# A change to a kernel

A Trainium2 kernel in raw Bass. Each change is traced through the code before it is run; then its result is given, and at the end why.

## The inputs

From the reference program:

~~~python
kernel_name = 'mk_seq_preln_d2_jaxref_r8_393f93'
~~~

The reference program's inputs, by name, type and shape:

~~~text
L0_attn_x: float32 [16, 512, 128]
L0_attn_w_dw: float32 [128, 3]
L0_attn_w_pw: float32 [128, 128]
L0_attn_w_qkv: float32 [384, 128]
L0_attn_w_o: float32 [128, 128]
L0_attn_w_gate: float32 [128, 128]
L0_attn_b_gate: float32 [128]
L0_attn_ln_g: float32 [128]
L0_attn_ln_b: float32 [128]
L0_attn_w_moe_gate: float32 [4, 128]
L0_attn_w1: float32 [4, 512, 128]
L0_attn_b1: float32 [4, 512]
L0_attn_w2: float32 [4, 128, 512]
L0_attn_b2: float32 [4, 128]
L0_ffn_gate_w: float32 [8, 128]
L0_ffn_expert_w1: float32 [8, 128, 256]
L0_ffn_expert_w2: float32 [8, 256, 128]
L0_ffn_ln_gamma: float32 [128]
L0_ffn_ln_beta: float32 [128]
L1_attn_Wq: float32 [128, 128]
L1_attn_Wk: float32 [128, 128]
L1_attn_Wv: float32 [128, 128]
L1_ffn_wr: float32 [128, 8]
L1_ffn_br: float32 [8]
L1_ffn_w1: float32 [8, 128, 512]
L1_ffn_b1: float32 [8, 512]
L1_ffn_w2: float32 [8, 512, 128]
L1_ffn_b2: float32 [8, 128]
~~~

## The kernel

This version passes the check below. Parts that the changes do not touch are left out, as marked.

~~~python
from contextlib import ExitStack
from dataclasses import dataclass
import numpy as np
import concourse.bass as bass
from concourse import mybir
F32 = mybir.dt.float32
F32R = mybir.dt.float32r
BF16 = mybir.dt.bfloat16
I32 = mybir.dt.int32
U32 = mybir.dt.uint32
ALU = mybir.AluOpType
ACT = mybir.ActivationFunctionType
AX = mybir.AxisListType
P = 128
BATCHES = 16
SEQ = 512
CT = SEQ // P
TOKENS = BATCHES * SEQ
TILES = TOKENS // P
HEADS, HD = 16, 8
MOE = 4
MOE_CHUNKS = 512 // P
EXPERTS = 8
LN_EPS = 1e-5
ROW = (132, 260)
COL_TV = 128
COL_X, COL_ID = 128, 257
SLOT = 256
REGION = TOKENS + SLOT
NSLOT = 40
DEPTH = 8
# ... lines 32 to 42 left out
WCOLS = {}
# ... lines 44 to 53 left out
NW = _columns()
CCOLS = {}
def _const_columns():
    at = 0
    for name, n in [("ident", P), ("cos", SEQ), ("sin", SEQ), ("tri", P), ("block", P),
                    ("heads", HEADS), ("before", P), ("ids", TILES), ("iota", EXPERTS),
# ... lines 60 to 62 left out
    return at
NCONST = _const_columns()
# ... lines 65 to 71 stand in the diff
    with ExitStack() as ctx:
        def sb(name, shape, dt=F32):
            return ctx.enter_context(nc.sbuf_tensor(name, shape, dt))
        X = sb("X", [P, TILES, P])
        W = sb("W", [P, NW])
        C = sb("C", [P, NCONST])
        before = sb("before", [P, P], BF16)
        ones = sb("ones", [P, P], BF16)
        minus_half = sb("minus_half", [P, CT])
        eps = sb("eps", [P, CT])
        scratch = sb("scratch", [P, 2])
# ... lines 83 to 87 left out
        PS = ctx.enter_context(nc.psum_tensor("PS", [P, 8, 512], F32))
        def w(name):
            a, b = WCOLS[name]
            return W[:, a:b]
        def c(name):
            a, b = CCOLS[name]
            return C[:, a:b]
        scattered = [[ctx.enter_context(nc.semaphore(f"scattered{layer}_{u}")) for u in range(2)] for layer in range(2)]
        stored = [[ctx.enter_context(nc.semaphore(f"stored{layer}_{u}")) for u in range(DEPTH)] for layer in range(2)]
        shared = dict(nc=nc, X=X, w=w, c=c, PS=PS, before=before, ones=ones,
                      minus_half=minus_half, eps=eps, scratch=scratch)
        slots = dict(slot_row=slot_row, slot_expert=slot_expert, where=where)
        with ExitStack() as front, ExitStack() as sems:
            H = front.enter_context(nc.sbuf_tensor("H", [P, TOKENS], F32))
# ... lines 102 to 109 stand in the diff
            routed(0, sems=sems, rows=rows_dram[0], weights=wr0, dest=mid_dram, stored=stored[0], **slots, **shared)
            softmax_attention(sems=sems, mid=mid_dram, rows=rows_dram[1], scattered=scattered[1], **slots, **shared)
            routed(1, sems=sems, rows=rows_dram[1], weights=wr1, dest=out, stored=stored[1], **slots, **shared)
def clear_semaphores(nc):
    nc.all_engine_barrier(sem_only=True)
    used = sorted(nc.released_uncleared_semaphores)
    nc.gpsimd.sem_clear(range(used[0], used[-1] + 1))
    nc.all_engine_barrier(sem_only=True)
def after_previous(eng, sem, b, per=1):
    if not (isinstance(b, int) and b == 0):
        eng.wait_ge(sem, b * per)
# ... lines 121 to 128 stand in the diff
        def sem(name):
            return sems.enter_context(nc.semaphore("a_" + name))
        st = sb("st", [P, CT, 6])
# ... lines 132 to 138 stand in the diff
        x1T = sb("x1T", [P, 2, SEQ])
        delta = sb("delta", [P, 2, SEQ])
# ... lines 141 to 145 left out
        vm = sb("vm", [P, 2, CT, 4, P])
# ... lines 147 to 152 left out
        state = sb("state", [P, CT - 1, P])
        den = sb("den", [P, 2, CT * HEADS])
# ... lines 155 to 162 stand in the diff
        scale2 = sb("scale2", [P, 2, CT])
        sb2 = sb("sb2", [P, 2, SEQ])
# ... lines 165 to 193 stand in the diff
        block = ctx.enter_context(nc.Block(no_gpsimd_drain=True))
        ident = c("ident")
        COPIES = 16 * 8
        def diagonal(t, u, tile):
            base = t[:, u, tile, 0, 0:1]
            ap = [list(base.ap[0]), [P + HD, 4], [4 * HD, 4], [1, HD]]
            return bass.AP(tensor=base.tensor, offset=base.offset, ap=ap)
# ... lines 201 to 210 stand in the diff
            steps(None, 0, 0, None, None, None)
            steps(None, 1, 1, 0, None, None)
# ... lines 213 to 216 left out
            with eng.Fori(0, (BATCHES - 6) // 2) as i:
# ... lines 218 to 220 left out
            steps(BATCHES - 2, 0, None, BATCHES - 1, BATCHES - 3, BATCHES - 4)
            steps(BATCHES - 1, 1, None, None, BATCHES - 2, BATCHES - 3)
            steps(None, 0, None, None, BATCHES - 1, BATCHES - 2)
        @block.sync
# ... lines 225 to 243 stand in the diff
                    for j in range(4):
                        for o in range(2):
                            to = 32 * j + HD // 2 * o
                            sp.dma_start(dst[to:to + HD // 2, u, :, :],
# ... lines 248 to 262 stand in the diff
            sp.wait_ge(x_in, 16 * BATCHES)
# ... lines 264 to 292 stand in the diff
                nc.gpsimd.tensor_tensor(x2c[:, :], x2c[:, :], sb2[:, 0, :], ALU.mult).then_inc(scaled, 1)
            def shift_z(b):
                pool.wait_ge(scaled, b + 1)
                nc.gpsimd.tensor_tensor(x2c[:, :], x2c[:, :], sb2[:, 1, :], ALU.add).then_inc(z_ready, 1)
            def mask_last(b, t):
                pool.wait_ge(raw_ready, 4 * b + t + 1)
# ... lines 299 to 304 stand in the diff
                    pool.wait_ge(gate_psum, c_ + 1)
                nc.gpsimd.tensor_tensor(delta[:, 1 - u, 1:], x1T[:, 1 - u, 1:], x1T[:, 1 - u, 0:SEQ - 1],
                                        ALU.subtract).then_inc(delta_ready, 1)
            def sum_rotated(f, n):
                pool.wait_ge(qk_read, 2 * f + n + 1)
                nc.gpsimd.tensor_tensor(rot[:, n, 0, :], rot[:, n, 0, :], rot[:, n, 1, :], ALU.add).then_inc(rot_summed, 1)
            def weigh_keys(f, u):
                pool.wait_ge(kp_ready, f + 1)
                after_previous(pool, den_psum, f)
# ... lines 314 to 320 stand in the diff
                    sum_rotated(f, 1)
                if b is not None:
# ... lines 323 to 338 stand in the diff
                    weigh_keys(f, u)
                if b is not None:
                    mask_last(b, 3)
            stages(pool, steps)
# ... lines 343 to 362 stand in the diff
            def values(b, u):
                pe.wait_ge(qk_read, 2 * b + 2)
                for t in range(CT):
                    mm = nc.tensor.matmul(PS[:, 0, t * P:(t + 1) * P], x1T[:, u, t * P:(t + 1) * P],
# ... lines 367 to 400 left out
            def weigh(b, u, t):
# ... lines 402 to 407 left out
                for j in range(4):
# ... lines 409 to 412 left out
                    for g in range(4):
                        mm = nc.tensor.matmul(PS[32 * g:32 * g + 32, 5, t * P:(t + 1) * P],
                                              vm[:, u, t, j, 32 * g:32 * g + 32],
# ... lines 416 to 418 left out
            def denominators(b):
                pe.wait_ge(prod_ready, b + 1)
                pe.wait_ge(state_ready, 3 * b + 1)
                for t in range(CT):
# ... lines 423 to 435 stand in the diff
                pe.wait_ge(attn_ready, b + 1)
                pe.wait_ge(th_ready, b + 1)
                nc.tensor.matmul(PS[:, 7, :], w("o"), attn[:, :], start=True, stop=True).then_inc(wo_psum, 1)
            def turn_x2(b):
                pe.wait_ge(x2_step, 2 * b + 2)
                for t in range(CT):
                    tokens = x2T[:, t * P:(t + 1) * P] if final(b) else x2T[:, :].rearrange("d (p t) -> d t p", t=CT)[:, t, :]
                    mm = nc.tensor.transpose(PS[:, 7, t * P:(t + 1) * P], tokens, ident)
                mm.then_inc(x2_psum, 1)
            def turn_z(b):
                pe.wait_ge(zn_ready, 1)
# ... lines 447 to 457 stand in the diff
                mm.then_inc(lg_psum, 1)
            def steps(b, u, n, f, c_, e_):
# ... lines 460 to 469 left out
                if b is not None:
                    update_state(b, u, 0)
# ... lines 472 to 497 stand in the diff
                    project(n, u, "k", 1)
# ... lines 499 to 520 stand in the diff
                nc.scalar.activation(x2c[:, :], x2T[:, :], ACT.Copy).then_inc(x2_copied, 1)
            def spread_scale2_out(b):
                act.wait_ge(shift2_ready, b + 1)
                after_previous(act, sb2_in, b, 16)
                act.dma_start(z_dram.rearrange("s (p t) -> p s t", p=P), scale2[:, :, :]).then_inc(scale2_out, 16)
            def spread_scale2_in(b):
                act.wait_ge(scale2_out, 16 * b + 16)
                after_previous(act, z_ready, b)
                act.dma_start(sb2[:, :, :], z_dram.unsqueeze(0).to_broadcast([P, 2, SEQ])).then_inc(sb2_in, 16)
            def normalise_last():
                act.wait_ge(shift2_ready, BATCHES)
                act.wait_ge(lg_psum, BATCHES - 1)
                for t in range(CT):
                    ins = nc.scalar.activation(z[:, t, :], PS[:, 7, t * P:(t + 1) * P], ACT.Identity,
                                               bias=scale2[:, 1, t:t + 1], scale=scale2[:, 0, t:t + 1])
                ins.then_inc(zn_ready, 1)
            def copy_v(b, u):
# ... lines 538 to 541 left out
                for t in range(CT):
                    src = PS[:, 0, t * P:(t + 1) * P].rearrange("p (g j m) -> p j g m", j=4, m=HD)
                    ins = nc.scalar.activation(diagonal(vm, u, t), src, ACT.Copy)
# ... lines 545 to 549 left out
            def raw_scores(b, t):
# ... lines 551 to 555 left out
                nc.scalar.activation(am[:, 3, :], PS[:, 4, :], ACT.Copy).then_inc(raw_ready, 1)
            def copy_k(b):
                act.wait_ge(kT_psum, b + 1)
                nc.scalar.activation(ktok[:, :, :].rearrange("p c d -> p (c d)"), PS[:, 6, P:CT * P],
                                     ACT.Copy).then_inc(ktok_ready, 1)
# ... lines 561 to 567 stand in the diff
                act.dma_start(den_dram.rearrange("h t p -> (h t) p"), denT[CT * HEADS:, :]).then_inc(den_out, 16)
            def spread_den_in(b):
                act.wait_ge(den_out, 16 * b + 16)
                after_previous(act, wo_psum, b)
                src = den_dram.rearrange("h t p -> h (t p)").unsqueeze(1).to_broadcast([HEADS, HD, SEQ])
# ... lines 573 to 578 stand in the diff
                after_previous(act, lg_psum, b)
                nc.scalar.activation(h[:, :], x2c[:, :], ACT.Identity, bias=w("ln_b"), scale=w("ln_g"))
                nc.scalar.activation(columns(H, b), x2c[:, :], ACT.Identity, bias=w("ln_b"), scale=w("ln_g")).then_inc(H_ready, 1)
            def scale_last():
                act.wait_ge(zT_psum, 1)
                nc.scalar.activation(h[:, :], PS[:, 7, :], ACT.Identity, bias=w("ln_b"), scale=w("ln_g"))
                nc.scalar.activation(columns(H, BATCHES - 1), PS[:, 7, :], ACT.Identity, bias=w("ln_b"),
                                     scale=w("ln_g")).then_inc(H_ready, 1)
# ... lines 587 to 591 left out
            def steps(b, u, n, f, c_, e_):
# ... lines 593 to 597 left out
                    exps(f, 0)
                if b is not None:
# ... lines 600 to 622 stand in the diff
                    raw_scores(b, 3)
                if e_ is not None:
                    copy_logits(e_, c_)
                if final(c_):
                    normalise_last()
                    scale_last()
                    copy_logits(c_, None)
# ... lines 630 to 654 stand in the diff
                for t in range(CT):
                    ins = nc.vector.bn_aggr(mv[:, t, :], st[:, t, :])
                ins.then_inc(ln1_stats, 1)
            def rotate(b, n):
                after_previous(dve, phi_ready, b, 2)
                dve.wait_ge(qk_psum, 2 * b + n + 1)
                nc.vector.tensor_tensor(rot[:, n, 0, :], PS[:, 1 - n, :], c("cos"), ALU.mult)
                for o in range(2):
                    at, to = slice(64 * o, 64 * o + 64), slice(64 - 64 * o, 128 - 64 * o)
                    ins = nc.vector.tensor_tensor(rot[to, n, 1, :], PS[at, 1 - n, :], c("sin")[at], ALU.mult)
# ... lines 665 to 677 left out
                nc.vector.tensor_tensor(state[:, t, :], PS[:, 6, 0:P], c("block"), ALU.mult).then_inc(state_ready, 1)
# ... lines 679 to 684 left out
            def mask_scores(b, t):
                for j in range(3):
# ... lines 687 to 691 left out
                    nc.vector.tensor_tensor(am[:, j, :].rearrange("p (g q) -> p g q", g=4),
                                            PS[:, 1 + j, :].rearrange("p (g q) -> p g q", g=4),
                                            c("tri").unsqueeze(1).to_broadcast([P, 4, P]), ALU.mult).then_inc(am_ready, 1)
            def divide(b):
                dve.wait_ge(am_used, 16 * b + 16)
                dve.wait_ge(rdT_in, 16 * b + 16)
                nc.vector.tensor_tensor(attn[:, :], PS[:, 5, :], rdT[:, :], ALU.mult).then_inc(attn_ready, 1)
            def close(b):
# ... lines 700 to 706 stand in the diff
                nc.vector.tensor_tensor(x2T[:, :], x2T[:, :], x1c[:, :], ALU.add).then_inc(x2_step, 1)
            def stats2(b):
                dve.wait_ge(x2_psum, b + 1)
                after_previous(dve, shift2_ready, b)
                for t in range(CT):
                    nc.vector.bn_stats(st2[:, t, :], PS[:, 7, t * P:(t + 1) * P]).then_inc(ln2, 1)
                wait_apart(dve, nc, ln2, CT * b + CT, scratch)
                for t in range(CT):
                    ins = nc.vector.bn_aggr(mv2[:, t, :], st2[:, t, :])
                ins.then_inc(ln2_stats, 1)
            def residual2(b):
# ... lines 718 to 728 stand in the diff
                    divide(c_)
# ... lines 730 to 750 left out
                if f is not None:
# ... lines 752 to 757 stand in the diff
        def sb(name, shape, dt=F32):
            return ctx.enter_context(nc.sbuf_tensor("m_" + name, shape, dt))
        def sem(name):
            return sems.enter_context(nc.semaphore("m_" + name))
# ... lines 762 to 767 left out
        carrier = sb("carrier", [P, CT])
# ... lines 769 to 786 left out
        block = ctx.enter_context(nc.Block(no_gpsimd_drain=True))
        ident = c("ident")
# ... lines 789 to 831 left out
        def _(sp):
            for q in range(MOE):
                sp.dma_start(raw2[:, q * SEQ:(q + 1) * SEQ], w2t[:, q * SEQ:(q + 1) * SEQ]).then_inc(w2_in[q], 16)
            sp.wait_ge(gT_ready, 1)
            sp.dma_start(gates_dram.rearrange("(h e) t p -> (e t) h p", h=2), gT[:, :, :]).then_inc(gates_out, 16)
            sp.wait_ge(gates_out, 16)
            def one(b, v, p, r, tp, tr):
                if b is not None:
                    if isinstance(b, int) and b == 1:
                        sp.wait_ge(w_split, 2 * MOE)
                    if not isinstance(b, int) or b >= 2:
                        sp.wait_ge(oe_ready, MOE * (b + (-1)))
                    src = gates_dram[:, bass.ds(b * CT, CT), :].rearrange("e t p -> e (t p)").unsqueeze(0)
                    sp.dma_start(gb[v][:, :, :], src.to_broadcast([P, MOE, SEQ])).then_inc(gb_in[v], 16)
            over_batches(sp, one)
            routing.sp_padding(sp)
        @block.gpsimd
        def _(pool):
            routing.pool_begin(pool)
            def sums(b, e, v):
                acc = oe[:, total_of(v), :]
                if e == 1:
                    pool.wait_ge(oe_ready, MOE * b + 1)
                    nc.gpsimd.tensor_tensor(carrier[:, :], minus_half[:, :], minus_half[:, :], ALU.mult).then_inc(carried, 1)
                    nc.gpsimd.tensor_tensor(acc, acc, XT[:, bass.ds(b * SEQ, SEQ)], ALU.add).then_inc(with_x, 1)
                    pool.wait_ge(with_x, b + 1)
                pool.wait_ge(oe_ready, MOE * b + e + 1)
                if e > 1:
                    pool.wait_ge(summed, 3 * b + e - 1)
                nc.gpsimd.tensor_tensor(acc, acc, oe[:, e, :], ALU.add).then_inc(summed, 1)
            def one(b, v, p, r, tp, tr):
                if p is not None:
                    sums(p, 2, 1 - v)
                    sums(p, 3, 1 - v)
                route(routing.pool_inverse_deviation, pool, p, 1 - v, tp)
                if b is not None:
                    sums(b, 1, v)
                route(routing.pool_scatter, pool, r, v, tr)
            over_batches(pool, one)
            routing.pool_end(pool)
# ... lines 872 to 1062 left out
        self.layer, self.nc, self.X, self.c, self.before, self.ones = layer, nc, X, c, before, ones
        self.minus_half, self.eps, self.scratch, self.rows = minus_half, eps, scratch, rows
# ... lines 1065 to 1068 left out
        self.bias = w("br1")
        self.bank = PS[:, bank, :]
        def sb(name, shape, dt=F32):
            return ctx.enter_context(nc.sbuf_tensor(f"r{layer}_" + name, shape, dt))
        def sem(name):
            return sems.enter_context(nc.semaphore(f"r{layer}_" + name))
        self.st = sb("st", [P, CT, 6])
        self.mv = sb("mv", [P, CT, 2])
        self.ve = sb("ve", [P, CT])
        self.rstd = sb("rstd", [P, CT])
# ... lines 1079 to 1088 left out
        self.shift = sb("shift", [P, CT])
# ... lines 1090 to 1110 left out
        self.xn_ready = sem("xn_ready")
# ... lines 1112 to 1313 left out
            mm = nc.tensor.transpose(self.bank[:, t * P:(t + 1) * P], self.row[:, u, t, 0:P], self.c("ident"))
# ... lines 1315 to 1372 left out
        def sb(name, shape, dt=F32):
            return ctx.enter_context(nc.sbuf_tensor(f"f{layer}_" + name, shape, dt))
        def sem(name):
            return sems.enter_context(nc.semaphore(f"f{layer}_" + name))
# ... lines 1377 to 1383 left out
        mv = sb("mv", [P, 2, 2, 2])
        ve = sb("ve", [P, 2, 2])
        rstd = sb("rstd", [P, 2, 2])
# ... lines 1387 to 1391 left out
        weights_in = [sem(f"weights_in{u}") for u in range(DEPTH)]
# ... lines 1393 to 1397 left out
        block = ctx.enter_context(nc.Block(no_gpsimd_drain=True))
        ident = c("ident")
# ... lines 1400 to 1408 left out
        def since(s, n):
            return not isinstance(s, int) or s >= n
# ... lines 1411 to 1413 left out
        def _(sp):
            def load(s, u):
                r = sp.value_load(slot_row[0:1, bass.ds(s, 1)], min_val=0, max_val=ROWS - SLOT)
                e = sp.value_load(slot_expert[0:1, bass.ds(s, 1)], min_val=0, max_val=EXPERTS - 1)
                if since(s, DEPTH):
                    sp.wait_ge(res_ready, s - (DEPTH - 1))
                sp.dma_start(row[:, u, :, :], rows[bass.ds(r, SLOT), :].rearrange("(p a) r -> p a r", a=2)).then_inc(rows_in[u], 16)
                sp.dma_start(wt[:, u, :], weights[bass.ds(e, 1), :, :].rearrange("o p n -> (o p) n")).then_inc(weights_in[u], 16)
            def store_pair(s, u):
                sp.wait_ge(res_ready, s + 2)
                sp.dma_start(dest[s * SLOT:(s + 2) * SLOT, :].rearrange("(n p a) d -> p n a d", n=2, a=2),
                             res[:, u:u + 2, :, :]).then_inc(stored[u + 1], 16)
            if layer:
                over_slots(sp, lambda s, u, turn: load(s, u))
            else:
                for s in range(NSLOT):
                    load(s, s % DEPTH)
                    if s >= DEPTH and s % 2:
                        store_pair(s - DEPTH - 1, (s - 1) % DEPTH)
                for u in range(0, DEPTH, 2):
                    store_pair(NSLOT - DEPTH + u, u)
                for u in range(1, DEPTH, 2):
                    sp.wait_ge(stored[u], 16 * NSLOT // DEPTH)
        @block.gpsimd
        def _(pool):
            def inverse_deviation(s, v):
                pool.wait_ge(mv_ready, s + 1)
                nc.gpsimd.tensor_tensor(ve[:, v, :], mv[:, v, :, 1], eps[:, 0:2], ALU.add).then_inc(ve_done, 1)
                pool.wait_ge(ve_done, s + 1)
                nc.gpsimd.tensor_tensor(rstd[:, v, :], ve[:, v, :], minus_half[:, 0:2], ALU.pow).then_inc(rstd_ready, 1)
# ... lines 1444 to 1603 left out
def softmax_attention(nc, sems, X, w, c, PS, before, ones, minus_half, eps, scratch, mid, rows, slot_row, slot_expert, where, scattered):
    with ExitStack() as ctx:
        def sb(name, shape, dt=F32):
            return ctx.enter_context(nc.sbuf_tensor("s_" + name, shape, dt))
        def sem(name):
            return sems.enter_context(nc.semaphore("s_" + name))
        qk = sb("qk", [P, P])
        st = sb("st", [P, CT, 6])
        mv = sb("mv", [P, CT, 2])
        ve = sb("ve", [P, CT])
        rstd = sb("rstd", [P, CT])
        xn = sb("xn", [P, CT, P])
# ... lines 1616 to 1630 left out
        xn_ready = sem("xn_ready"); xT_psum = sem("xT_psum"); xT_ready = sem("xT_ready")
# ... lines 1632 to 1635 left out
        block = ctx.enter_context(nc.Block(no_gpsimd_drain=True))
        ident = c("ident")
        routing = Routing(1, ctx, nc, sems, X, w, c, PS, before, ones, minus_half, eps, scratch, rows, slot_row, slot_expert, where,
                          bank=7, scattered=scattered, x_ready=x_ready)
        OUT = (6, 1)
# ... lines 1641 to 1658 left out
        def _(sp):
            routing.sp_padding(sp)
        @block.gpsimd
        def _(pool):
            def inverse_deviation(b):
                pool.wait_ge(ln_stats, b + 1)
                nc.gpsimd.tensor_tensor(ve[:, :], mv[:, :, 1], eps[:, 0:CT], ALU.add).then_inc(ve_done, 1)
                pool.wait_ge(ve_done, b + 1)
                nc.gpsimd.tensor_tensor(rstd[:, :], ve[:, :], minus_half[:, :], ALU.pow).then_inc(rstd_ready, 1)
# ... lines 1668 to 1695 left out
            def turn_xn(b):
                pe.wait_ge(xn_ready, b + 1)
                after_previous(pe, v_ready, b)
                for t in range(CT):
                    mm = nc.tensor.transpose(PS[:, 0, t * P:(t + 1) * P], xn[:, t, :], ident)
                mm.then_inc(xT_psum, 1)
# ... lines 1702 to 1708 left out
                    mm = nc.tensor.matmul(PS[:, 0, t * P:(t + 1) * P], xT[:, u, t * P:(t + 1) * P], w("v1"),
                                          start=True, stop=True)
# ... lines 1711 to 1819 left out
            def normalise(b):
                dve.wait_ge(rstd_ready, b + 1)
                after_previous(dve, xT_psum, b)
                for t in range(CT):
                    xt = X[:, bass.ds(b * CT + t, 1), :].rearrange("p o d -> p (o d)")
                    ins = nc.vector.tensor_scalar(xn[:, t, :], xt, mv[:, t, 0:1], rstd[:, t:t + 1],
                                                  ALU.subtract, ALU.mult)
                ins.then_inc(xn_ready, 1)
# ... lines 1828 to 1898 left out
    wsmall = np.concatenate([t[n] for n in WCOLS], axis=1)
    w1t = i["L0_attn_w1"].transpose(2, 0, 1).reshape(P, MOE * 512)
# ... lines 1901 to 1921 left out
~~~

## The check

Each version is built for the chip and then run in the instruction-level simulator with its race detector on. The run must end, and the outputs must be finite and agree with the reference within bounds. A version can fail by a data race, a semaphore race, a deadlock, NaN or inf, wrong values, a read of memory that it has not written, or a refusal by the build. The simulator fills memory that was never written with NaN and refuses most reads of bytes that still belong to an earlier tile.

## Change 1, to the kernel above

~~~diff
--- before.py
+++ after.py
@@ -65,7 +65,6 @@
 def program(nc, x, xt, wsmall, consts, w1t, w2t, wr0, wr1, out):
     rows_dram = [nc.dram_tensor(f"rows{i}", (ROWS, ROW[i]), F32, kind="Internal").ap() for i in range(2)]
     gates_dram = nc.dram_tensor("gates", (MOE, TILES, P), F32, kind="Internal").ap()
-    rstd_dram = nc.dram_tensor("rstd_rows", (SEQ,), F32, kind="Internal").ap()
     z_dram = nc.dram_tensor("z_rows", (2, SEQ), F32, kind="Internal").ap()
     den_dram = nc.dram_tensor("den_rows", (HEADS, CT, P), F32, kind="Internal").ap()
     mid_dram = nc.dram_tensor("mid", (NSLOT * SLOT, P), F32, kind="Internal").ap()
@@ -102,8 +101,8 @@
             LG = front.enter_context(nc.sbuf_tensor("LG", [P, TILES * MOE], F32))
             raw1 = front.enter_context(nc.sbuf_tensor("raw1", [P, MOE * 512], F32))
             w1_in = [sems.enter_context(nc.semaphore(f"w1_in{q}")) for q in range(MOE)]
-            attention_front(sems=sems, x=x, xt=xt, wsmall=wsmall, consts=consts, W=W, C=C, rstd_dram=rstd_dram, z_dram=z_dram,
-                            den_dram=den_dram, H=H, LG=LG, raw1=raw1, w1_in=w1_in, w1t=w1t, **shared)
+            setup(sems=sems, wsmall=wsmall, consts=consts, W=W, C=C, **shared)
+            attention_front(sems=sems, x=x, xt=xt, z_dram=z_dram, den_dram=den_dram, H=H, LG=LG, raw1=raw1, w1_in=w1_in, w1t=w1t, **shared)
             mixture(sems=sems, H=H, LG=LG, raw1=raw1, w1_in=w1_in, gates_dram=gates_dram, w2t=w2t, rows=rows_dram[0], scattered=scattered[0], **slots, **shared)
         clear_semaphores(nc)
         with ExitStack() as sems:
@@ -121,8 +120,30 @@
 def wait_apart(dve, nc, sem, value, scratch):
     dve.wait_ge(sem, value)
     nc.vector.memset(scratch[:, 0:1], 0.0)
-def attention_front(nc, sems, X, w, c, PS, before, ones, minus_half, eps, scratch, H, LG, raw1, w1_in, w1t, x, xt, wsmall, consts, W, C,
-                    rstd_dram, z_dram, den_dram):
+def setup(nc, sems, wsmall, consts, W, C, X, w, c, PS, before, ones, minus_half, eps, scratch):
+    with ExitStack() as ctx:
+        sem = lambda n: sems.enter_context(nc.semaphore(n))
+        weights_in, consts_in, made = sem("weights_in"), sem("consts_in"), sem("made")
+        block = ctx.enter_context(nc.Block(no_gpsimd_drain=True))
+        @block.sync
+        def _(sp):
+            sp.dma_start(W[:, :], wsmall).then_inc(weights_in, 16)
+            sp.dma_start(C[:, :], consts).then_inc(consts_in, 16)
+            sp.wait_ge(weights_in, 16)
+            sp.wait_ge(consts_in, 16)
+        @block.vector
+        def _(dve):
+            nc.vector.memset(ones[:, :], 1.0)
+            nc.vector.memset(minus_half[:, :], -0.5)
+            nc.vector.memset(eps[:, :], LN_EPS)
+            nc.vector.memset(scratch[:, 1:2], 0.0)
+            dve.wait_ge(consts_in, 16)
+            nc.vector.tensor_copy(before[:, :], c("before"))
+            dve.wait_ge(weights_in, 16)
+            nc.vector.tensor_scalar(w("b_gate"), w("b_gate"), 0.5, None, ALU.mult)
+            nc.vector.tensor_scalar(w("o"), w("o"), 0.5, None, ALU.mult)
+            nc.vector.tensor_scalar(w("v1"), w("v1"), float(P) ** -0.5, None, ALU.mult).then_inc(made, 1)
+def attention_front(nc, sems, X, w, c, PS, before, ones, minus_half, eps, scratch, H, LG, raw1, w1_in, w1t, x, xt, z_dram, den_dram):
     with ExitStack() as ctx:
         def sb(name, shape, dt=F32):
             return ctx.enter_context(nc.sbuf_tensor(name, shape, dt))
@@ -132,7 +153,9 @@
         mv = sb("mv", [P, CT, 2])
         ve = sb("ve", [P, CT])
         rstd = sb("rstd", [P, CT])
-        rb = sb("rb", [P, SEQ])
+        shift = sb("shift", [P, CT])
+        xn = sb("xn", [P, CT, P])
+        carrier = sb("carrier", [P, CT])
         x1c = sb("x1c", [P, SEQ])
         xnT = sb("xnT", [P, SEQ + 2])
         taps = sb("taps", [P, 3, P])
@@ -155,8 +178,9 @@
         denT = sb("denT", [P, P])
         rdT = sb("rdT", [P, SEQ])
         attn = rdT
-        th = sb("th", [P, SEQ])
+        centre = state[:, 0, :]
         x2T = sb("x2T", [P, SEQ])
+        th = x2T
         st2 = sb("st2", [P, CT, 6])
         mv2 = sb("mv2", [P, CT, 2])
         ve2 = sb("ve2", [P, CT])
@@ -165,29 +189,27 @@
         x2c = sb("x2c", [P, SEQ])
         h = sb("h", [P, SEQ])
         z = h[:, :].rearrange("p (c d) -> p c d", c=CT)
-        minus_one = sb("minus_one", [P, CT]); negated2 = sb("negated2", [P, CT])
-        centre = state[:, 0, :]
-        weights_in = sem("weights_in"); consts_in = sem("consts_in"); made = sem("made")
-        x_in = sem("x_in"); xt_in = sem("xt_in"); xnT_in = sem("xnT_in"); zeroed = sem("zeroed"); act_const = sem("act_const")
+        minus_one = sb("minus_one", [P, CT]); negated = sb("negated", [P, CT]); negated2 = sb("negated2", [P, CT])
+        x_in = sem("x_in"); xt_in = sem("xt_in"); zeroed = sem("zeroed"); act_const = sem("act_const")
         ln1 = sem("ln1"); ln1_stats = sem("ln1_stats"); ve1_done = sem("ve1_done"); rstd1_ready = sem("rstd1_ready")
-        rstd_out = sem("rstd_out"); rb_in = sem("rb_in"); xn_ready = sem("xn_ready")
-        centre_ready = sem("centre_ready"); centred_psum = sem("centred_psum")
+        xn_ready = sem("xn_ready"); xnT_psum = sem("xnT_psum"); xnT_ready = sem("xnT_ready")
+        centre_ready = sem("centre_ready"); centred_psum = sem("centred_psum"); router_ready = sem("router_ready")
         taps_made = sem("taps_made"); pw_psum = sem("pw_psum"); x1_ready = sem("x1_ready")
         delta_ready = sem("delta_ready")
         qk_psum = sem("qk_psum"); qk_read = sem("qk_read"); rot_summed = sem("rot_summed"); exp_ready = sem("exp_ready")
         phi_ready = sem("phi_ready"); v_psum = sem("v_psum"); v_ready = sem("v_ready")
         kT_psum = sem("kT_psum"); ktok_ready = sem("ktok_ready")
         q_stacked = sem("q_stacked"); k_stacked = sem("k_stacked")
-        x1_copied = sem("x1_copied"); x2_copied = sem("x2_copied")
+        x1_copied = sem("x1_copied"); carried = sem("carried")
         kp_ready = sem("kp_ready"); prod_ready = sem("prod_ready")
         scores_psum = sem("scores_psum"); am_ready = sem("am_ready"); raw_ready = sem("raw_ready"); last_ready = sem("last_ready"); am_used = sem("am_used")
         state_psum = sem("state_psum"); state_ready = sem("state_ready")
         den_psum = sem("den_psum"); den_step = sem("den_step"); denT_psum = sem("denT_psum"); denT_ready = sem("denT_ready")
         den_out = sem("den_out"); rdT_in = sem("rdT_in")
-        attn_ready = sem("attn_ready"); gate_psum = sem("gate_psum")
+        num_psum = sem("num_psum"); attn_ready = sem("attn_ready"); gate_psum = sem("gate_psum")
         wo_psum = sem("wo_psum"); th_ready = sem("th_ready"); x2_step = sem("x2_step")
         x2_psum = sem("x2_psum"); ln2 = sem("ln2"); ln2_stats = sem("ln2_stats"); ve2_done = sem("ve2_done")
-        rstd2_ready = sem("rstd2_ready"); shift2_ready = sem("shift2_ready"); x_added = sem("x_added")
+        rstd2_ready = sem("rstd2_ready"); shift1_ready = sem("shift1_ready"); shift2_ready = sem("shift2_ready"); x_added = sem("x_added"); x2_copied = sem("x2_copied")
         scale2_out = sem("scale2_out"); sb2_in = sem("sb2_in"); scaled = sem("scaled"); z_ready = sem("z_ready")
         zn_ready = sem("zn_ready"); zT_psum = sem("zT_psum"); H_ready = sem("H_ready")
         lg_psum = sem("lg_psum"); lg_ready = sem("lg_ready")
@@ -201,10 +223,10 @@
         XT = X[:, :, :].rearrange("p t d -> p (t d)")
         def columns(t, b):
             return t[:, bass.ds(b * SEQ, SEQ)]
+        def final(c_):
+            return isinstance(c_, int) and c_ == BATCHES - 1
         def tokens(b, t):
             return H[:, bass.ds(b * SEQ + t * P, P)]
-        def final(c_):
-            return isinstance(c_, int) and c_ == BATCHES - 1
         def since(b, n):
             return not isinstance(b, int) or b >= n
         def stages(eng, steps):
@@ -225,19 +247,9 @@
         def _(sp):
             def load(b):
                 after_previous(sp, x_in, b, 16)
-                src = x[bass.ds(b, 1), :, :].rearrange("o (p c) d -> p (o c) d", p=P)
+                src = x[bass.ds(b, 1), :, :].rearrange("o (c p) d -> p (o c) d", p=P)
                 sp.dma_start(columns(H, b).rearrange("p (c d) -> p c d", c=CT), src).then_inc(x_in, 16)
                 sp.dma_start(columns(XT, b), xt[:, bass.ds(b * SEQ, SEQ)]).then_inc(xt_in, 16)
-            def load_rows(b):
-                after_previous(sp, pw_psum, b)
-                sp.dma_start(xnT[:, 2:], xt[:, bass.ds(b * SEQ, SEQ)]).then_inc(xnT_in, 16)
-            def spread_rstd(b):
-                sp.wait_ge(rstd1_ready, b + 1)
-                after_previous(sp, rb_in, b, 16)
-                sp.dma_start(rstd_dram.rearrange("(p t) -> p t", p=P), rstd[:, :]).then_inc(rstd_out, 16)
-                sp.wait_ge(rstd_out, 16 * b + 16)
-                after_previous(sp, xn_ready, b)
-                sp.dma_start(rb[:, :], rstd_dram.unsqueeze(0).to_broadcast([P, SEQ])).then_inc(rb_in, 16)
             def stack(b, u):
                 for which, (src, dst, signal) in enumerate([(qphi, qr, q_stacked), (kphi, kr, k_stacked)]):
                     sp.wait_ge(phi_ready, 2 * b + which + 1)
@@ -248,15 +260,9 @@
                                          src[64 * o + 16 * j:64 * o + 16 * j + 16, u, :]).then_inc(signal, 16)
             def steps(b, u, n, f, c_, e_):
                 if n is not None:
-                    if not isinstance(n, int) or n > 1:
-                        load(n)
-                    load_rows(n)
-                    spread_rstd(n)
+                    load(n)
                 if f is not None:
                     stack(f, 1 - u)
-            load(0)
-            sp.dma_start(C[:, :], consts).then_inc(consts_in, 16)
-            load(1)
             stages(sp, steps)
             for q in range(MOE):
                 sp.dma_start(raw1[:, q * SEQ:(q + 1) * SEQ], w1t[:, q * SEQ:(q + 1) * SEQ]).then_inc(w1_in[q], 16)
@@ -264,29 +270,20 @@
         @block.gpsimd
         def _(pool):
             nc.gpsimd.memset(minus_one[:, :], -1.0).then_inc(act_const, 1)
+            nc.gpsimd.memset(carrier[:, :], 0.0)
             nc.gpsimd.memset(xnT[:, 0:2], 0.0)
-            nc.gpsimd.memset(delta[:, :, 0:1], 0.0).then_inc(act_const, 1)
-            pool.wait_ge(act_const, 2)
-            pool.wait_ge(made, 1)
-            def inverse_deviation(b):
-                pool.wait_ge(ln1_stats, b + 1)
-                nc.gpsimd.tensor_tensor(ve[:, :], mv[:, :, 1], eps[:, 0:CT], ALU.add).then_inc(ve1_done, 1)
-                pool.wait_ge(ve1_done, b + 1)
-                after_previous(pool, rstd_out, b, 16)
-                nc.gpsimd.tensor_tensor(rstd[:, :], ve[:, :], minus_half[:, :], ALU.pow).then_inc(rstd1_ready, 1)
-            def inverse_deviation2(b):
-                pool.wait_ge(ln2_stats, b + 1)
-                nc.gpsimd.tensor_tensor(negated2[:, :], mv2[:, :, 0], minus_one[:, :], ALU.mult)
-                nc.gpsimd.tensor_tensor(ve2[:, :], mv2[:, :, 1], eps[:, 0:CT], ALU.add).then_inc(ve2_done, 1)
-                pool.wait_ge(ve2_done, b + 1)
-                after_previous(pool, scale2_out, b, 16)
-                nc.gpsimd.tensor_tensor(scale2[:, 0, :], ve2[:, :], minus_half[:, :], ALU.pow).then_inc(rstd2_ready, 1)
-                pool.wait_ge(rstd2_ready, b + 1)
-                nc.gpsimd.tensor_tensor(scale2[:, 1, :], negated2[:, :], scale2[:, 0, :], ALU.mult).then_inc(shift2_ready, 1)
-            def scale_x(b):
-                pool.wait_ge(rb_in, 16 * b + 16)
-                pool.wait_ge(xnT_in, 16 * b + 16)
-                nc.gpsimd.tensor_tensor(xnT[:, 2:], xnT[:, 2:], rb[:, :], ALU.mult).then_inc(xn_ready, 1)
+            nc.gpsimd.memset(delta[:, :, 0:1], 0.0)
+            nc.gpsimd.memset(vm[:, :, :, :, :], 0.0).then_inc(zeroed, 1)
+            pool.wait_ge(act_const, 1)
+            def inverse_deviation(b, stats_ready, mean_var, sums, done, result, ready, offset, offset_ready, used, below, per=1):
+                pool.wait_ge(stats_ready, b + 1)
+                after_previous(pool, used, b, per)
+                nc.gpsimd.tensor_tensor(below[:, :], mean_var[:, :, 0], minus_one[:, :], ALU.mult)
+                nc.gpsimd.tensor_tensor(sums[:, :], mean_var[:, :, 1], eps[:, 0:CT], ALU.add).then_inc(done, 1)
+                pool.wait_ge(done, b + 1)
+                nc.gpsimd.tensor_tensor(result, sums[:, :], minus_half[:, :], ALU.pow).then_inc(ready, 1)
+                pool.wait_ge(ready, b + 1)
+                nc.gpsimd.tensor_tensor(offset, below[:, :], result, ALU.mult).then_inc(offset_ready, 1)
             def scale_z(b):
                 pool.wait_ge(x2_copied, b + 1)
                 pool.wait_ge(sb2_in, 16 * b + 16)
@@ -299,6 +296,11 @@
                 last = am[:, 3, :].rearrange("p (g q) -> p g q", g=4)
                 nc.gpsimd.tensor_tensor(last, last, c("tri").unsqueeze(1).to_broadcast([P, 4, P]),
                                         ALU.mult).then_inc(last_ready, 1)
+            def keep_x1(b, u):
+                after_previous(pool, x2_step, b, 2)
+                after_previous(pool, carried, b)
+                nc.gpsimd.tensor_tensor(carrier[:, :], minus_half[:, :], minus_half[:, :], ALU.mult).then_inc(carried, 1)
+                nc.gpsimd.tensor_copy(x1c[:, :], x1T[:, u, :]).then_inc(x1_copied, 1)
             def differences(f, u, c_):
                 pool.wait_ge(x1_ready, f + 1)
                 if c_ is not None:
@@ -314,7 +316,7 @@
                 nc.gpsimd.tensor_tensor(prod[:, :], qphi[:, 1 - u, :], kp[:, :], ALU.mult).then_inc(prod_ready, 1)
             def steps(b, u, n, f, c_, e_):
                 if n is not None:
-                    inverse_deviation(n)
+                    inverse_deviation(n, ln1_stats, mv, ve, ve1_done, rstd[:, :], rstd1_ready, shift[:, :], shift1_ready, xn_ready, negated)
                 if f is not None:
                     sum_rotated(f, 0)
                     differences(f, u, c_)
@@ -323,16 +325,13 @@
                     mask_last(b, 0)
                 if e_ is not None:
                     scale_z(e_)
-                if n is not None:
-                    scale_x(n)
-                if b is None and n is not None and n == 0:
-                    nc.gpsimd.memset(vm[:, :, :, :, :], 0.0).then_inc(zeroed, 1)
-                if b is not None:
+                if b is not None:
+                    keep_x1(b, u)
                     mask_last(b, 1)
                 if e_ is not None:
                     shift_z(e_)
                 if c_ is not None:
-                    inverse_deviation2(c_)
+                    inverse_deviation(c_, ln2_stats, mv2, ve2, ve2_done, scale2[:, 0, :], rstd2_ready, scale2[:, 1, :], shift2_ready, scale2_out, negated2, 16)
                 if b is not None:
                     mask_last(b, 2)
                 if f is not None:
@@ -343,20 +342,24 @@
         @block.tensor
         def _(pe):
             pe.wait_ge(centre_ready, 1)
-            nc.tensor.matmul(PS[:, 1, 0:3 * P], centre, taps[:, :, :].rearrange("p k d -> p (k d)"), start=True, stop=True)
-            nc.tensor.matmul(PS[:, 2, 0:EXPERTS], centre, w("router0"), start=True, stop=True).then_inc(centred_psum, 1)
+            nc.tensor.matmul(PS[:, 1, 0:EXPERTS], centre, w("router0"), start=True, stop=True).then_inc(centred_psum, 1)
             pe.wait_ge(taps_made, 1)
-            def pointwise(b):
+            def turn_xn(b):
                 pe.wait_ge(xn_ready, b + 1)
                 after_previous(pe, v_ready, b)
-                if since(b, 2):
-                    pe.wait_ge(denT_ready, b + (-1))
+                for t in range(CT):
+                    mm = nc.tensor.transpose(PS[:, 0, t * P:(t + 1) * P], xn[:, t, :], ident)
+                mm.then_inc(xnT_psum, 1)
+            def pointwise(b):
+                pe.wait_ge(xnT_ready, b + 1)
                 for k in range(3):
                     mm = nc.tensor.matmul(PS[:, 0, :], taps[:, k, :], xnT[:, k:k + SEQ], start=(k == 0), stop=(k == 2))
                 mm.then_inc(pw_psum, 1)
             def project(b, u, name, n):
                 pe.wait_ge(x1_ready, b + 1)
                 after_previous(pe, qk_read, b, 2)
+                if isinstance(b, int) and b == 0 and n == 0:
+                    pe.wait_ge(router_ready, 1)
                 if n == 0 and since(b, 2):
                     pe.wait_ge(am_ready, 12 * (b + (-1)) - 2)
                 nc.tensor.matmul(PS[:, 1 - n, :], w(name), x1T[:, u, :], start=True, stop=True).then_inc(qk_psum, 1)
@@ -423,13 +426,15 @@
                     mm = nc.tensor.matmul(PS[:, 6, P + t * HEADS:P + (t + 1) * HEADS], prod[:, t * P:(t + 1) * P],
                                           c("heads"), start=False, stop=True, skip_group_check=True)
                 mm.then_inc(den_psum, 1)
-            def turn_den(b):
+            def turn_den(b, c_):
                 pe.wait_ge(den_step, 2 * b + 2)
-                pe.wait_ge(v_ready, BATCHES if isinstance(b, int) and b >= BATCHES - 2 else b + 2)
-                nc.tensor.transpose(PS[:, 0, 0:P], den[:, :, :].rearrange("p a n -> p (a n)"), ident).then_inc(denT_psum, 1)
+                if c_ is not None:
+                    pe.wait_ge(ln2, CT * c_ + CT)
+                nc.tensor.transpose(PS[:, 7, 0:P], den[:, :, :].rearrange("p a n -> p (a n)"), ident).then_inc(denT_psum, 1)
             def gate(b, u):
                 if since(b, 2):
                     pe.wait_ge(lg_ready, b + (-1))
+                pe.wait_ge(denT_ready, BATCHES if final(b) else b + 2)
                 pe.wait_ge(delta_ready, b + 1)
                 nc.tensor.matmul(PS[:, 7, :], w("gate"), delta[:, u, :], start=True, stop=True).then_inc(gate_psum, 1)
             def project_out(b):
@@ -447,11 +452,13 @@
                 for t in range(CT):
                     mm = nc.tensor.transpose(PS[:, 7, t * P:(t + 1) * P], z[:, t, :], ident)
                 mm.then_inc(zT_psum, 1)
-            def logits(b, c_):
+            def logits(b, c_, d):
                 pe.wait_ge(H_ready, b + 1)
                 bank = 0 if final(c_) and not final(b) else 7
                 if c_ is not None:
                     pe.wait_ge(ln2, CT * c_ + CT)
+                if d is not None:
+                    pe.wait_ge(denT_ready, d + 1)
                 for t in range(CT):
                     mm = nc.tensor.matmul(PS[:, bank, t * MOE:(t + 1) * MOE], h[:, t * P:(t + 1) * P], w("moe_gate"),
                                           start=True, stop=True)
@@ -472,26 +479,29 @@
                     weigh(b, u, 0)
                     scores(b, u, 1, f)
                     denominators(b)
+                if n is not None:
+                    turn_xn(n)
                 if c_ is not None:
                     turn_x2(c_)
                 if b is not None:
                     update_state(b, u, 1)
-                    turn_den(b)
                     weigh(b, u, 1)
                     scores(b, u, 2, f)
+                if b is not None:
+                    turn_den(b, c_)
                 if n is not None:
                     pointwise(n)
                 if b is not None:
                     update_state(b, u, 2)
                     weigh(b, u, 2)
                     scores(b, u, 3, f)
+                if e_ is not None:
+                    logits(e_, c_, b)
                 if n is not None:
                     project(n, u, "q", 0)
-                if e_ is not None:
-                    logits(e_, c_)
                 if final(c_):
                     turn_z(c_)
-                    logits(c_, None)
+                    logits(c_, None, None)
                 if b is not None:
                     weigh(b, u, 3)
                 if n is not None:
@@ -499,22 +509,27 @@
             stages(pe, steps)
         @block.scalar
         def _(act):
-            act.dma_start(W[:, :], wsmall).then_inc(weights_in, 16)
             nc.scalar.preload_act_table(ACT.Exp)
-            act.wait_ge(act_const, 2)
+            act.wait_ge(act_const, 1)
+            act.wait_ge(zeroed, 1)
             act.wait_ge(centred_psum, 1)
-            nc.scalar.activation(taps[:, :, :].rearrange("p k d -> p (k d)"), PS[:, 1, 0:3 * P], ACT.Copy)
-            nc.scalar.activation(w("router0"), PS[:, 2, 0:EXPERTS], ACT.Copy).then_inc(taps_made, 1)
-            act.wait_ge(zeroed, 1)
+            nc.scalar.activation(w("router0"), PS[:, 1, 0:EXPERTS], ACT.Copy).then_inc(router_ready, 1)
+            def copy_xnT(b):
+                act.wait_ge(xnT_psum, b + 1)
+                after_previous(act, pw_psum, b)
+                nc.scalar.activation(xnT[:, 2:], PS[:, 0, :], ACT.Copy).then_inc(xnT_ready, 1)
+            def normalise(b):
+                act.wait_ge(shift1_ready, b + 1)
+                after_previous(act, xnT_psum, b)
+                for t in range(CT):
+                    ins = nc.scalar.activation(xn[:, t, :], tokens(b, t), ACT.Identity, bias=shift[:, t:t + 1], scale=rstd[:, t:t + 1])
+                ins.then_inc(xn_ready, 1)
             def copy_x1(b, u):
                 act.wait_ge(pw_psum, b + 1)
                 if since(b, 2):
+                    act.wait_ge(x1_copied, b + (-1))
                     act.wait_ge(delta_ready, b + (-1))
                 nc.scalar.activation(x1T[:, u, :], PS[:, 0, :], ACT.Copy).then_inc(x1_ready, 1)
-            def keep_x1(b, u):
-                after_previous(act, x2_step, b, 2)
-                act.wait_ge(x1_ready, b + 1)
-                nc.scalar.activation(x1c[:, :], x1T[:, u, :], ACT.Copy).then_inc(x1_copied, 1)
             def keep_x2(b):
                 act.wait_ge(x2_step, 2 * b + 2)
                 after_previous(act, H_ready, b)
@@ -561,7 +576,7 @@
             def copy_den(b):
                 act.wait_ge(denT_psum, b + 1)
                 after_previous(act, den_out, b, 16)
-                nc.scalar.activation(denT[:, :], PS[:, 0, 0:P], ACT.Copy).then_inc(denT_ready, 1)
+                nc.scalar.activation(denT[:, :], PS[:, 7, 0:P], ACT.Copy).then_inc(denT_ready, 1)
             def spread_den_out(b):
                 act.wait_ge(denT_ready, b + 1)
                 after_previous(act, rdT_in, b, 16)
@@ -573,6 +588,8 @@
                 act.dma_start(rdT[:, :], src).then_inc(rdT_in, 16)
             def gate_tanh(b):
                 act.wait_ge(gate_psum, b + 1)
+                after_previous(act, x2_psum, b)
+                after_previous(act, x_added, b)
                 nc.scalar.activation(th[:, :], PS[:, 7, :], ACT.Tanh, bias=w("b_gate"), scale=0.5).then_inc(th_ready, 1)
             def scale_h(b):
                 act.wait_ge(z_ready, b + 1)
@@ -600,23 +617,28 @@
                     raw_scores(b, 0)
                 if f is not None:
                     exps(f, 1)
+                if n is not None:
+                    normalise(n)
+                if f is not None:
                     copy_v(f, 1 - u)
                 if b is not None:
                     raw_scores(b, 1)
-                    keep_x1(b, u)
-                    copy_den(b)
-                    spread_den_out(b)
+                if n is not None:
+                    copy_xnT(n)
                 if e_ is not None:
                     scale_h(e_)
                 if c_ is not None and not final(c_):
                     keep_x2(c_)
                 if b is not None:
                     raw_scores(b, 2)
-                    spread_den_in(b)
+                    copy_den(b)
+                    spread_den_out(b)
                 if c_ is not None and not final(c_):
                     spread_scale2_out(c_)
                 if n is not None:
                     copy_x1(n, u)
+                if b is not None:
+                    spread_den_in(b)
                 if c_ is not None and not final(c_):
                     spread_scale2_in(c_)
                 if b is not None:
@@ -630,25 +652,9 @@
             stages(act, steps)
         @block.vector
         def _(dve):
-            nc.vector.memset(ones[:, :], 1.0)
-            nc.vector.memset(minus_half[:, :], -0.5)
-            nc.vector.memset(scratch[:, 1:2], 0.0)
-            nc.vector.memset(eps[:, :], LN_EPS).then_inc(made, 1)
-            def prepare():
-                dve.wait_ge(consts_in, 16)
-                nc.vector.tensor_copy(before[:, :], c("before"))
-                nc.vector.tensor_scalar(centre, ident, 1.0 / P, None, ALU.subtract)
-                dve.wait_ge(weights_in, 16)
-                nc.vector.tensor_scalar(w("b_gate"), w("b_gate"), 0.5, None, ALU.mult)
-                nc.vector.tensor_scalar(w("o"), w("o"), 0.5, None, ALU.mult)
-                nc.vector.tensor_scalar(w("v1"), w("v1"), float(P) ** -0.5, None, ALU.mult)
-                for k in range(2):
-                    nc.vector.tensor_scalar(taps[:, k, :], w("pw"), w("dw")[:, k:k + 1], None, ALU.mult)
-                nc.vector.scalar_tensor_tensor(taps[:, 2, :], w("pw"), w("dw")[:, 2:3], ident, ALU.mult,
-                                               ALU.add).then_inc(centre_ready, 1)
             def stats(b):
                 dve.wait_ge(x_in, 16 * b + 16)
-                after_previous(dve, rstd1_ready, b)
+                after_previous(dve, shift1_ready, b)
                 for t in range(CT):
                     nc.vector.bn_stats(st[:, t, :], tokens(b, t)).then_inc(ln1, 1)
                 wait_apart(dve, nc, ln1, CT * b + CT, scratch)
@@ -700,7 +706,6 @@
                 dve.wait_ge(wo_psum, b + 1)
                 dve.wait_ge(th_ready, b + 1)
                 after_previous(dve, x2_copied, b)
-                after_previous(dve, x_added, b)
                 nc.vector.scalar_tensor_tensor(x2T[:, :], th[:, :], 1.0, PS[:, 7, :], ALU.add, ALU.mult).then_inc(x2_step, 1)
                 dve.wait_ge(x2_step, 2 * b + 1)
                 dve.wait_ge(x1_copied, b + 1)
@@ -718,11 +723,15 @@
                 dve.wait_ge(x2_step, 2 * b + 2)
                 dve.wait_ge(xt_in, 16 * b + 16)
                 nc.vector.tensor_tensor(columns(XT, b), columns(XT, b), x2T[:, :], ALU.add).then_inc(x_added, 1)
+            def make_taps():
+                nc.vector.tensor_scalar(centre, ident, 1.0 / P, None, ALU.subtract).then_inc(centre_ready, 1)
+                for k in range(2):
+                    nc.vector.tensor_scalar(taps[:, k, :], w("pw"), w("dw")[:, k:k + 1], None, ALU.mult)
+                nc.vector.scalar_tensor_tensor(taps[:, 2, :], w("pw"), w("dw")[:, 2:3], ident, ALU.mult,
+                                               ALU.add).then_inc(taps_made, 1)
             def steps(b, u, n, f, c_, e_):
                 if n is not None:
                     stats(n)
-                    if isinstance(n, int) and n == 0:
-                        prepare()
                 if f is not None:
                     rotate(f, 0)
                 if c_ is not None:
@@ -752,6 +761,7 @@
                     prefix(f, 1 - u)
                 if b is not None:
                     mask_scores(b, 3)
+            make_taps()
             stages(dve, steps)
 def mixture(nc, sems, X, w, c, PS, before, ones, minus_half, eps, scratch, H, LG, raw1, w1_in, gates_dram, w2t, rows, slot_row, slot_expert, where, scattered):
     with ExitStack() as ctx:
~~~

### Trace

1. The hunks in diff order.
 - `rstd_dram` is removed. `setup` is called before `attention_front`: it loads W and C and fills ones, minus_half, eps, before and the scaled weights, on `weights_in`, `consts_in`, `made`.
 - Buffers: `rb` goes; `shift`, `xn`, `carrier`, `negated` come; `th` becomes an alias of `x2T`; `centre` stays in `state[:, 0, :]`.
 - Semaphores: `rstd_out`, `rb_in`, `xnT_in` go; `xnT_psum`, `xnT_ready`, `router_ready`, `shift1_ready`, `carried`, `num_psum` come.
 - sync: x is loaded as `(c p)`; `load_rows` and `spread_rstd` go.
 - gpsimd: memsets regrouped, one shared `inverse_deviation`, `scale_x` removed, `keep_x1` moved here.
 - PE: router matmul in bank 1, `turn_xn` in bank 0, `turn_den` moved from bank 0 to bank 7 and later in the step, `gate` gains a `denT_ready` wait, `logits` gains one too.
 - ACT: `normalise`, `copy_xnT`, `copy_den` from bank 7, extra waits in `gate_tanh`, reordered steps.
 - DVE: memsets and `prepare` leave, `make_taps` comes, `stats` waits `shift1_ready`, `close` loses its `x_added` wait.

2. Setup. Who writes W and C before use? The sync DMAs; DVE waits `consts_in` 16 and `weights_in` 16 before touching them, and sync waits for both as well. The attention block follows in another `Block`. Whether the block's end is a full barrier is not printed; the existing sequence of attention_front then mixture relies on the same boundary to hand over H. The doubtful part is unseen, and nothing printed contradicts the order.

3. Space. Per partition `rb` (2048 B) and `th` (2048 B) leave; `xn` (2048 B) and three tiles of 16 B enter. The total shrinks.

4. Layout of x. With `(c p)`, tile t, partition p is token 128t+p. `normalise` writes `xn[:, t, :]`, and `turn_xn` puts its transpose into columns t*P to (t+1)*P, so xnT is in token order, matching `xt`. Mean removal is now in `bias=shift = -mean*rstd`, so the taps no longer need multiplying by `centre`. The router still gets it, in `PS[:, 1, 0:EXPERTS]`. The arithmetic agrees.

5. Bank 1 at start. `project(0, ..., "q", 0)` writes `PS[:, 1, :]`. Can it overtake the ACT copy of the router? `pe.wait_ge(router_ready, 1)` under `b == 0 and n == 0` closes this.

6. Bank 0. `turn_xn(b)` waits `v_ready` b, so `copy_v(b-1)` has read the bank. `pointwise(b)` waits `xnT_ready` b+1, after the copy. `values(b)` waits `qk_read` 2b+2, which follows `x1_ready` b+1, after `copy_x1`. xnT is rewritten only after `pw_psum` b. All ordered.

7. xn, rstd and shift. The pool rewrites them after `xn_ready` b; ACT rewrites xn after `xnT_psum` b; DVE rewrites mv after `shift1_ready` b. These cover the reads of batch b-1.

8. x1c on gpsimd. `keep_x1(b)` has no `x1_ready` wait of its own. In the same steps call `differences(f)` with f=b+1 waited `x1_ready` b+2; for b=15 the previous call waited 16. `copy_x1` waits `x1_copied` b-1 before reusing the x1T half. x1c is rewritten after `x2_step` 2b, which is past `close(b-1)`.

9. th over x2T. `gate_tanh(b)` waits `x2_psum` b (PE transpose of b-1 read) and `x_added` b (the DVE read). ACT's own `keep_x2(b-1)` is covered by the `gate_psum` b+1 wait: `gate(b)` waits `denT_ready` through at least `copy_den(b)`, which ACT issues after `keep_x2(b-1)`; DVE's `x2_copied` wait in `close` covers DVE's own write. `close` reads th and writes x2T at equal addresses, element for element.

10. Bank 7 order. By the signature `(b, u, n, f, c_, e_)` and the printed call `steps(BATCHES - 2, 0, None, BATCHES - 1, BATCHES - 3, BATCHES - 4)`, c_ = b-1 and e_ = b-2. On PE, inside one call, the printed order is: `denominators(b)`, `turn_xn(n)`, `turn_x2(c_)`, `update_state(b, u, 1)`, ..., `turn_den(b, c_)`, ..., `logits(e_, c_, b)`. Does the new wait in `gate` fit that order?

11. The wait is `pe.wait_ge(denT_ready, BATCHES if final(b) else b + 2)`. `denT_ready` rises by one per `copy_den`, which for batch k waits `denT_psum` k+1, raised by `turn_den(k)`. So `gate(0)` needs `denT_ready` 2: `copy_den(1)`, hence `turn_den(1)`.

12. The call site of `gate` is in omitted lines. Could a late call make the wait satisfiable? Take the call with b=1, c_=0.
 - `turn_x2(0)` waits `x2_step` 2.
 - Both increments come from `close(0)`, which waits `th_ready` 1 and `wo_psum` 1.
 - `th_ready` 1 comes from `gate_tanh(0)`, which waits `gate_psum` 1, raised by `gate(0)`.
 - `gate(0)` waits `denT_ready` 2, which needs `turn_den(1)`.
 - `turn_den(1)` is issued on PE after `turn_x2(0)` in the same call.
 If `gate(0)` sits before `turn_x2(0)`, PE stops at `gate(0)`; if after, PE stops at `turn_x2(0)`. Either place closes a cycle.

13. Might counts from elsewhere help? The only printed increment of `denT_ready` is in `copy_den`, called once per b. The value is zero at start, one after batch 0, and stays at one. A middle trip, b=8, c_=7: `turn_x2(7)` needs `gate(7)`, which needs 9, from `turn_den(8)`, later on PE. The end, b=15, c_=14: `gate(14)` needs 16, from `turn_den(15)`, after `turn_x2(14)`. Only `gate(15)`, wanting 16, would be satisfiable. The old wait of this form, `v_ready` b+2 in `turn_den`, was met because v runs one batch ahead; `denT_ready` does not.

14. Remaining places, briefly. `turn_den(b, c_)` waits `ln2` CT*c_+CT, so bank 7 has been read by stats2. `logits(e_, c_, b)` waits `denT_ready` b+1, from `turn_den(b)` just before it. ACT issues `copy_den(b)` before `copy_logits`. No earlier race shows in the first trips.

15. Weighing. The steps before b=1, c_=0 show no fault in the printed lines. From there PE cannot advance on any schedule, and every other engine drains up to its waits. The forecast is a hang while batch 1 is processed, before any output is written.

Verdict before the run: it deadlocks (chance of passing: 4 in 100).

### Result

The version deadlocked.

~~~text
DeadlockException: Deadlock detected!
simulate(): machine quiescent with 11 timeline(s) still parked — deadlock:
  Core 0: PE waits for ACT, ACT waits for PE.
  The program has branches, so an instruction said to be still to come may never run.
  Core 0: PE is stuck at I-967 (EventSemaphore, just before kernel.py:439): a_denT_ready (Sem170) is 1 and must be >= 2. ACT I-2768 (Activation, kernel.py:579) would add 1, but comes 26 instructions after I-2732, where ACT is stuck; 6 more instructions would add to it.
  Core 0: ACT is stuck at I-2732 (Activation, kernel.py:593): a_gate_psum (Sem175) is 0 and must be >= 1. PE I-968 (Matmult, kernel.py:439) would add 1, but comes 1 instruction after I-967, where PE is stuck; 7 more instructions would add to it.
  Core 0: DVE is stuck at I-3455 (EventSemaphore, just before kernel.py:698): a_scores_psum (Sem160) is 16 and must be >= 17. PE I-984 (Matmult, kernel.py:392) would add 1, but comes 15 instructions after I-967, where PE is stuck; 111 more instructions woul
~~~

## Trying a fix

Step 12 found this cycle, in its gate-before-`turn_x2` form: PE at I-967 sees `a_denT_ready` 1 against 2, ACT at I-2732 `a_gate_psum` 0 against 1. `gate(b)` follows `turn_den(b)`, not `turn_den(b + 1)`; it must await `copy_den(b)`, count `b + 1`.

~~~diff
--- before.py
+++ after.py
@@ -435,5 +435,5 @@
                 if since(b, 2):
                     pe.wait_ge(lg_ready, b + (-1))
-                pe.wait_ge(denT_ready, BATCHES if final(b) else b + 2)
+                pe.wait_ge(denT_ready, b + 1)
                 pe.wait_ge(delta_ready, b + 1)
                 nc.tensor.matmul(PS[:, 7, :], w("gate"), delta[:, u, :], start=True, stop=True).then_inc(gate_psum, 1)
~~~

`gate(0)` now needs count 1, which the message shows reached; `gate(15)` still needs 16. The wait still holds bank 7 until `copy_den(b)` has read it, and `turn_den(b, c_)` waits for `ln2` before the next transpose there. Space and semaphores stay the same. The remaining risk is a race or cycle from batch 1 onward that the stop hid, chiefly around `th` over `x2T` and the left-out call orders. Chance of passing: 83 in 100.

The patched version passed the check.

The run confirms that all 16 batches finish without a deadlock or reported race; it was not run on a chip. The patch cures the fault and leaves the rest of the change as it is. The call of `gate` is left out; if it is made with `c_`, as the message bears out for `gate(0)`, then from batch 2 on `logits(e_, c_, b)` comes before `gate(b)` and already waits for the same count, so from there on the new wait adds nothing. The other hunks are not proven separately.

## Why change 1 failed

The deciding rule comes from the code: a wait cannot be met when the increment it needs lies behind that same wait in the engines' own streams.

Before the change `turn_den` wrote `PS[:, 0, 0:P]` and `copy_den` read it there, so `gate`, in bank 7, needed no `denT_ready` wait.

A chip would hang as well: the Trainium skill's page on debugging hangs lists unsatisfiable semaphore waits as a cause.

The trace in hindsight. The forecast of a deadlock was right, and steps 11 to 13 decided it. Step 12 worked around the left-out call of `gate` by treating both placements; the message settles that PE stops at the `gate(0)` wait itself, with the count that step 13 gave. Step 12 closed the cycle on PE, through `turn_den(1)`; the message closes it through ACT, where `copy_den(1)` lies behind `gate_tanh(0)`, which waits for `gate(0)`. It also bears out step 15's place, batch 1 in progress. The doubt in step 2 about the block boundary after `setup` raised no fault in the patched version, and no second fault showed.

To carry over. When a wait is added in pipelined steps, count how far the semaphore's producer has really run at that place, and check that the increment it needs does not lie behind the new wait, on the same engine or through another engine that waits for it.
